# A change to a kernel

A Trainium2 kernel in raw Bass. Each change is traced through the code before it is run; then its result is given, and at the end why.

## The reference

~~~python
import numpy as np
import jax
import jax.numpy as jnp
def _softmax(x, axis=-1):
    return jax.nn.softmax(x, axis=axis)
def _gelu(x):
    return jax.nn.gelu(x, approximate=True)
def _silu(x):
    return jax.nn.silu(x)
def _sigmoid(x):
    return jax.nn.sigmoid(x)
def _layernorm(x, axis=-1, eps=1e-05):
    m = jnp.mean(x, axis=axis, keepdims=True)
    v = jnp.var(x, axis=axis, keepdims=True)
    return (x - m) / jnp.sqrt(v + eps)
def _scatter_add(tgt, idx, src, axis=0):
    return tgt.at[idx].add(src)
def _segment_sum(src, seg, n):
    return jax.ops.segment_sum(src, seg, n)
kernel_name = 'mk_adj_preln_d1_adj_r2_1dba7e'
def setup_inputs(seed: int=0):
    np.random.seed(seed)
    _w = jnp.asarray
    def _rec_inputs():
        import jax
        import jax.numpy as jnp
        _gk = jax.random.key(seed)
        x = -0.0002928 + 1 * jax.random.normal(jax.random.fold_in(_gk, 1), (4096, 256), jnp.float32)
        _a = jax.random.bernoulli(jax.random.fold_in(_gk, 2), 0.000488281, (4096, 4096))
        _a = jnp.logical_or(_a, jnp.swapaxes(_a, -1, -2))
        _a = jnp.logical_or(_a, jnp.eye(4096, dtype=bool))
        _af = _a.astype(jnp.float32)
        _af = _af * jax.random.uniform(jax.random.fold_in(_gk, 3), (4096, 4096), jnp.float32, 0.05, 1)
        adj = _af
        return (x, adj)
    x, adj = _rec_inputs()
    def _L0_gnn_setup():
        import jax, jax.numpy as jnp
        import numpy as np
        N = 4096
        DIN = 256
        DOUT = 256
        key = jax.random.key(seed)
        k1, k2, k3 = jax.random.split(key, 3)
        x = jax.random.normal(k1, (N, DIN), dtype=jnp.float32)
        adj = jax.random.uniform(k2, (N, N), dtype=jnp.float32)
        W = jax.random.normal(k3, (DIN, DOUT), dtype=jnp.float32) * (1.0 / np.sqrt(DIN))
        b = jnp.zeros((DOUT,), dtype=jnp.float32)
        return {'x': x, 'adj': adj, 'W': W, 'b': b}
    _L0_gnn_all = _L0_gnn_setup()
    _L0_gnn_in = {k: v for k, v in _L0_gnn_all.items() if k in ('W', 'b')}
    del _L0_gnn_all
    return {'x': x, 'adj': adj, 'L0_gnn_W': _L0_gnn_in['W'], 'L0_gnn_b': _L0_gnn_in['b']}
def reference(x, adj, L0_gnn_W, L0_gnn_b):
    import jax
    import jax.numpy as jnp
    def _L0_gnn_ref(x, adj, W, b):
        import jax, jax.numpy as jnp
        import numpy as np
        N = 4096
        DIN = 256
        DOUT = 256
        rowsum = adj.sum(axis=1)
        d_inv_sqrt = jnp.where(rowsum > 0, rowsum ** (-0.5), 0.0)
        normalized_adj = d_inv_sqrt[:, None] * adj * d_inv_sqrt[None, :]
        support = normalized_adj @ x
        out = support @ W + b
        return jax.nn.relu(out)
    h = jnp.maximum(_layernorm(x, axis=-1), 0.0)
    x = x + _L0_gnn_ref(h, adj, L0_gnn_W, L0_gnn_b)
    return x
_drawn_inputs = setup_inputs
def setup_inputs(seed=0):
    import zlib
    import numpy as np
    out = dict(_drawn_inputs(seed))
    spreads = {'L0_gnn_b': (0.0, 0.1)}
    factors = {}
    for name, (base, spread) in spreads.items():
        noise = np.random.default_rng([zlib.crc32(name.encode()), seed]).standard_normal(out[name].shape)
        drawn = base * np.exp(spread * noise) if base else spread * noise
        out[name] = jnp.asarray(drawn.astype(out[name].dtype))
    for name, factor in factors.items():
        out[name] = (out[name] * factor).astype(out[name].dtype)
    return out
~~~

## The kernel

This version passes the check below.

~~~python
from contextlib import ExitStack
import numpy as np
import concourse.bass as bass
from concourse import mybir
ALU = mybir.AluOpType
ACT = mybir.ActivationFunctionType
AX = mybir.AxisListType
F32 = mybir.dt.float32
BF16 = mybir.dt.bfloat16
F32R = mybir.dt.float32r
P = 128
QN = 4
R = 32
BANK = 512
DMA = 16
EPS = 1e-5
TINY = float(np.finfo(np.float32).tiny)
def at_least(eng, sem, value):
    if not isinstance(value, int) or value > 0:
        eng.wait_ge(sem, value)
def build(nc, x, adj, w, b, out):
    N, D = x.shape
    SPAN = N // QN
    NT = SPAN // R
    TG = 4
    NS = NT // TG
    GW = TG * R
    KD = D // P
    XP = 4
    XT = NT // XP
    AR = 4
    RING = 4
    SUMMED = 5
    WHOLE = 3
    QA = QN - 1
    FIRST_TAKES = 6
    SPLIT = 1
    BUSY = 4
    D_AT = 2
    LAG = 4
    adj_rows = adj.rearrange("(q t r) c -> t r q c", q=QN, r=R)
    x_rows = x.rearrange("(q t r) f -> q r t f", q=QN, r=R)
    out_rows = out.rearrange("(q t r) f -> t q r f", q=QN, r=R)
    def left_groups(T):
        return TG * (T * (T - 1) // 2 + T)
    def left_end(n):
        T, s = divmod(n, TG)
        return left_groups(T) + (s + 1) * T
    PAIRS = TG * (NS - 1) // 2
    def pair(u):
        i, s = divmod(u, TG)
        if i < NS // 2 - 1:
            return (NS - 2 - i, s), (i, s)
        return (i, 2 * s), (i, 2 * s + 1)
    def right_groups(u):
        return left_groups(NS) + NS * u
    def place(k):
        if k < TG:
            return NT - TG + k
        T, s = pair((k - TG) // 2)[k % 2]
        return TG * T + s
    def group_end(k):
        if k < TG:
            return left_groups(NS) - TG + k + 1
        u = (k - TG) // 2
        return right_groups(u + 1) if k % 2 else right_groups(u) + NS - 1 - pair(u)[0][0]
    def finished(groups):
        return sum(group_end(k) + LAG <= groups for k in range(NT)) if groups > left_groups(NS) else 0
    with ExitStack() as ctx:
        def sb(name, shape, dt=F32):
            return ctx.enter_context(nc.sbuf_tensor(name, shape, dt))
        def ps(name, shape):
            return ctx.enter_context(nc.psum_tensor(name, shape, F32))
        def sem(name):
            return ctx.enter_context(nc.semaphore(name))
        w_sb = sb("w_sb", [P, KD, D])
        b_sb = sb("b_sb", [P, D])
        ident = sb("ident", [P, P])
        same_r = sb("same_r", [P, P])
        own_q = sb("own_q", [P, QN])
        minus_half = sb("minus_half", [P, XT])
        stats = sb("stats", [P, NT, 6])
        mean2 = sb("mean2", [P, XT])
        mean_dif = sb("mean_dif", [P, XT])
        mean_dif2 = sb("mean_dif2", [P, XT])
        m2 = sb("m2", [P, XT])
        m2_eps = sb("m2_eps", [P, XT])
        mean = sb("mean", [P, NT])
        var = sb("var", [P, NT])
        rstd = sb("rstd", [P, NT])
        natural = [sb(f"natural{s}", [P, QN, SPAN]) for s in range(TG)]
        diag = [sb(f"diag{s}", [P, TG, P]) for s in range(TG)]
        at = [sb(f"at{k}", [P, TG, P]) for k in range(RING)]
        hi = [sb(f"hi{k}", [P, TG, P], F32R) for k in range(RING)]
        lo = [sb(f"lo{k}", [P, TG, P], F32R) for k in range(RING)]
        part_sum = sb("part_sum", [P, NT, QN])
        own_part = sb("own_part", [P, QN])
        row_sum = sb("row_sum", [P, 1])
        row_safe = [sb(f"row_safe{e}", [P, 1]) for e in range(2)]
        row_pos = [sb(f"row_pos{e}", [P, 1]) for e in range(2)]
        row_pow = [sb(f"row_pow{e}", [P, 1]) for e in range(2)]
        d = sb("d", [P, NT])
        G = sb("G", [P, NT, 2, D], F32R)
        acc = sb("acc", [P, NT, D])
        x_again = sb("x_again", [P, TG, D])
        result = [sb(f"result{s}", [P, D]) for s in range(TG)]
        def half(k, i):
            return at[k][:, 2 * i:2 * i + 2, :].rearrange("p t r -> p (t r)")
        centred = [half(j // 2, j % 2) for j in range(AR)]
        hT = [half(2 + j // 2, j % 2) for j in range(AR)]
        hi_total, total = w_sb[:, 0, :], w_sb[:, 1, :]
        junk = [x_again[:, 2 * i:2 * i + 2, :].rearrange("p s f -> p (s f)").bitcast(BF16) for i in range(2)]
        bank = ps("bank", [P, TG, BANK])
        ps_hT = [ps(f"ps_hT{j}", [P, BANK]) for j in range(AR)]
        ps_sum = ps_hT
        x_landed = [sem(f"x_landed{c}") for c in range(XP)]
        x_again_landed = [sem(f"x_again_landed{s}") for s in range(TG)]
        w_landed = sem("w_landed")
        b_landed = sem("b_landed")
        consts_made = sem("consts_made")
        stats_made = sem("stats_made")
        mean_ready = sem("mean_ready")
        rstd_ready = sem("rstd_ready")
        centred_ready = sem("centred_ready")
        hT_made = sem("hT_made")
        hT_ready = sem("hT_ready")
        hw_made = sem("hw_made")
        hw_ready = sem("hw_ready")
        natural_landed = [sem(f"natural_landed{s}") for s in range(TG)]
        quarter_summed = sem("quarter_summed")
        last_summed = sem("last_summed")
        diag_moved = sem("diag_moved")
        sum_made = sem("sum_made")
        own_summed = sem("own_summed")
        sum_ready = sem("sum_ready")
        pow_done = sem("pow_done")
        d_ready = sem("d_ready")
        G_ready = sem("G_ready")
        at_ready = sem("at_ready")
        hi_ready = sem("hi_ready")
        lo_ready = sem("lo_ready")
        lo_ready2 = sem("lo_ready2")
        group_used = sem("group_used")
        G_hi_made = sem("G_hi_made")
        hi_saved = sem("hi_saved")
        acc_saved = sem("acc_saved")
        hi_totalled = sem("hi_totalled")
        bank_taken = sem("bank_taken")
        biased_ready = sem("biased_ready")
        result_ready = sem("result_ready")
        stored = [sem(f"stored{s}") for s in range(TG)]
        pool_step = sem("pool_step")
        block = ctx.enter_context(nc.Block())
        def rows_of(eng, groups):
            if groups and 2 * groups % RING == 0:
                with eng.Fori(0, 2) as h:
                    for e in range(2):
                        yield 2 * h + e, e * groups
            else:
                for s in range(TG):
                    yield s, s * groups
        def at_free(k, i):
            return k - (2 * RING if i < TG else RING) + 1
        def right_part(slot, first, W):
            flat = natural[slot][:, :, :].rearrange("p q c -> p (q c)")
            return flat[:, first * QN * GW:(first + W) * QN * GW].rearrange("p (q c) -> p q c", q=QN)
        def looped_pairs(eng):
            for i in range(NS // 2):
                if i < NS // 2 - 1:
                    with eng.Fori(0, 2) as h:
                        for e in range(2):
                            yield TG * i + 2 * h + e, TG * i + e, e
                else:
                    for e in range(2):
                        yield TG * i + e, TG * i + e, e
        @block.sync
        def _(sp):
            for c in range(XP):
                for q in range(QN):
                    sp.dma_start(acc[q * R:(q + 1) * R, c * XT:(c + 1) * XT, :],
                                 x_rows[q, :, c * XT:(c + 1) * XT, :]).then_inc(x_landed[c], DMA)
                if c == 0:
                    sp.dma_start(w_sb[:, :, :], w.rearrange("(k p) n -> p k n", p=P)).then_inc(w_landed, DMA)
            for n in range(NT):
                s = n % TG
                if n >= TG:
                    sp.wait_ge(quarter_summed, QA * (n - TG + 1))
                    sp.wait_ge(last_summed, QA * (n - TG + 1))
                    sp.wait_ge(diag_moved, n - TG + 1)
                    if n >= 2 * TG:
                        sp.wait_ge(at_ready, left_end(n - TG) - TG * (n // TG - 1))
                for q in range(QN):
                    sp.dma_start(natural[s][q * R:(q + 1) * R, :, :],
                                 adj_rows[n, :, :, q * SPAN:(q + 1) * SPAN]).then_inc(natural_landed[s], DMA)
            sp.dma_start(b_sb[:, :], b.partition_broadcast(P)).then_inc(b_landed, DMA)
            def load_pair(u):
                first = 0
                for T, s in pair(u):
                    W = NS - 1 - T
                    for q in range(QN):
                        sp.dma_start(right_part(u % TG, first, W)[q * R:(q + 1) * R],
                                     adj_rows[TG * T + s, :, :, q * SPAN + GW * (T + 1):(q + 1) * SPAN]
                                     ).then_inc(natural_landed[u % TG], DMA)
                    first += W
            def load_x(k):
                for q in range(QN):
                    sp.dma_start(x_again[q * R:(q + 1) * R, k % TG, :], x_rows[q, :, place(k), :]).then_inc(
                        x_again_landed[k % TG], DMA)
            def store(k):
                sp.wait_ge(result_ready, k + 1)
                for q in range(QN):
                    sp.dma_start(out_rows[place(k), q], result[k % TG][q * R:(q + 1) * R, :]).then_inc(
                        stored[k % TG], DMA)
                if k + TG < NT:
                    load_x(k + TG)
            k = 0
            for u in range(PAIRS):
                free = left_end(NT - TG + u) if u < TG else right_groups(u - TG + 1)
                diagonal = NT - TG if u < TG else NT
                for k in range(k, finished(free - 1)):
                    store(k)
                k = finished(free - 1)
                if u < TG:
                    sp.wait_ge(quarter_summed, QA * (NT - TG + u + 1))
                    sp.wait_ge(last_summed, QA * (NT - TG + u + 1))
                    sp.wait_ge(diag_moved, NT - TG + u + 1)
                sp.wait_ge(at_ready, free - diagonal)
                load_pair(u)
                if u == 1:
                    sp.wait_ge(quarter_summed, QA * NT)
                    for f in range(TG):
                        load_x(f)
            for k in range(k, NT):
                store(k)
            for s in range(TG):
                sp.wait_ge(stored[s], QN * DMA * (NT // TG))
        @block.scalar
        def _(act):
            def sum_quarter(n, q):
                if q == 0:
                    act.wait_ge(natural_landed[n % TG], QN * DMA * (n // TG + 1))
                if q == 0:
                    at_least(act, quarter_summed, QA * n)
                elif q == 1:
                    at_least(act, last_summed, QA * min(n, WHOLE))
                else:
                    act.wait_ge(quarter_summed, QA * n + q - 1)
                nc.scalar.activation(junk[q % 2], natural[n % TG][:, q, :], ACT.Copy,
                                     accum_out=part_sum[:, n, q:q + 1]).then_inc(
                                         *((quarter_summed, 1) if q < QA else (last_summed, QA)))
            def take_hw(t):
                if t % XT == 0:
                    act.wait_ge(rstd_ready, t // XT + 1)
                act.wait_ge(hw_made, t + 1)
                nc.scalar.activation(acc[:, t, :], bank[:, t % AR, 0:D], ACT.Copy,
                                     scale=rstd[:, t:t + 1]).then_inc(hw_ready, 1)
            def round_group(k, diagonal):
                act.wait_ge(at_ready, k - diagonal + 1)
                at_least(act, group_used, k - RING + 1)
                nc.scalar.copy(hi[k % RING][:, :, :], at[k % RING][:, :, :]).then_inc(hi_ready, 1)
            def round_diag(k, n):
                act.wait_ge(diag_moved, n + 1)
                at_least(act, group_used, k - RING + 1)
                nc.scalar.copy(hi[k % RING][:, :, :], diag[n % TG][:, :, :]).then_inc(hi_ready, 1)
            for t in range(FIRST_TAKES):
                take_hw(t)
            t = FIRST_TAKES
            for n in range(SUMMED):
                for q in range(QN if n < WHOLE else QA):
                    take_hw(t)
                    t += 1
                    sum_quarter(n, q)
            for t in range(t, NT):
                take_hw(t)
            k = 0
            for n in range(NT):
                T, s = divmod(n, TG)
                if T >= 1:
                    act.wait_ge(group_used, left_groups(T) - TG + s + 1)
                    nc.scalar.copy(acc[:, n - TG, :], bank[:, s, 0:D]).then_inc(hi_saved, 1)
                quarters = list(range(QA)) if SUMMED <= n + 1 < NT else []
                for g in range(T):
                    round_group(k, TG * T)
                    k += 1
                    if T >= BUSY and quarters:
                        sum_quarter(n + 1, quarters.pop(0))
                if s == TG - 1:
                    for j in range(TG):
                        round_diag(k, TG * T + j)
                        k += 1
                for q in quarters:
                    sum_quarter(n + 1, q)
            for k in range(k, right_groups(PAIRS)):
                round_group(k, NT)
        @block.gpsimd
        def _(pool):
            step = [0]
            def then(ins):
                step[0] += 1
                ins.then_inc(pool_step, 1)
                pool.wait_ge(pool_step, step[0])
            then(nc.gpsimd.memset(minus_half[:, :], -0.5))
            then(nc.gpsimd.memset(ident[:, :], 0.0))
            then(nc.gpsimd.memset(same_r[:, :], 0.0))
            then(nc.gpsimd.memset(own_q[:, :], 0.0))
            then(nc.gpsimd.affine_select(out=ident[:, :], in_=ident[:, :], compare_op=ALU.not_equal, fill=1.0,
                                         base=0, pattern=[[-1, P]], channel_multiplier=1))
            for q in range(QN):
                v = same_r[:, :].rearrange("p (a r) -> p a r", a=QN)
                then(nc.gpsimd.affine_select(out=v, in_=v, compare_op=ALU.not_equal, fill=1.0,
                                             base=-q * R, pattern=[[0, QN], [-1, R]], channel_multiplier=1))
                then(nc.gpsimd.memset(own_q[q * R:(q + 1) * R, q:q + 1], 1.0))
            pool.sem_inc(consts_made, 1)
            for c in range(XP):
                tiles = slice(c * XT, (c + 1) * XT)
                st = stats[:, tiles, :]
                pool.wait_ge(stats_made, (c + 1) * XT)
                then(nc.gpsimd.tensor_tensor(out=mean2[:, :], in0=st[:, :, 1], in1=st[:, :, 4], op=ALU.add))
                nc.gpsimd.tensor_scalar(mean[:, tiles], mean2[:, :], 0.5, None, ALU.mult).then_inc(mean_ready, 1)
                then(nc.gpsimd.tensor_tensor(out=mean_dif[:, :], in0=st[:, :, 1], in1=st[:, :, 4], op=ALU.subtract))
                nc.gpsimd.tensor_tensor(out=m2[:, :], in0=st[:, :, 2], in1=st[:, :, 5], op=ALU.add)
                then(nc.gpsimd.tensor_tensor(out=mean_dif2[:, :], in0=mean_dif[:, :], in1=mean_dif[:, :], op=ALU.mult))
                nc.gpsimd.tensor_scalar(m2_eps[:, :], m2[:, :], 1.0 / D, EPS, ALU.mult, ALU.add)
                then(nc.gpsimd.tensor_scalar(mean_dif2[:, :], mean_dif2[:, :], 0.25, None, ALU.mult))
                then(nc.gpsimd.tensor_tensor(out=var[:, tiles], in0=mean_dif2[:, :], in1=m2_eps[:, :], op=ALU.add))
                nc.gpsimd.tensor_tensor(out=rstd[:, tiles], in0=var[:, tiles],
                                        in1=minus_half[:, :], op=ALU.pow).then_inc(rstd_ready, 1)
            def subtract(k, slot, src):
                pool.wait_ge(hi_ready, k + 1)
                at_least(pool, group_used, k - RING + 1)
                nc.gpsimd.tensor_tensor(out=lo[slot][:, SPLIT:, :], in0=src[slot][:, SPLIT:, :],
                                        in1=hi[slot][:, SPLIT:, :].bitcast(F32),
                                        op=ALU.subtract).then_inc(lo_ready2, 1)
            for T in range(NS):
                for i, (s, j0) in enumerate(rows_of(pool, T)):
                    n = TG * T + s
                    for g in range(max(T, 1)):
                        if g < T:
                            subtract(left_groups(T) + s * T + g, (j0 + g) % RING, at)
                        if g == min(D_AT, max(T - 1, 0)):
                            at_least(pool, d_ready, n - 1)
                            pool.wait_ge(sum_ready, n + 1)
                            nc.gpsimd.tensor_tensor(out=row_pow[i % 2][:, :], in0=row_safe[i % 2][:, :],
                                                    in1=minus_half[:, 0:1], op=ALU.pow).then_inc(pow_done, 1)
                            pool.wait_ge(pow_done, n + 1)
                            nc.gpsimd.tensor_tensor(out=d[:, bass.ds(n, 1)], in0=row_pow[i % 2][:, :],
                                                    in1=row_pos[i % 2][:, :], op=ALU.mult).then_inc(d_ready, 1)
                for j in range(TG):
                    subtract(left_groups(T) + TG * T + j, j, diag)
            for u, _, _ in looped_pairs(pool):
                for j in range(NS):
                    subtract(right_groups(u) + j, j % RING, at)
        @block.vector
        def _(dve):
            def moments(i):
                for j in range(AR):
                    t = AR * i + j
                    nc.vector.bn_stats(stats[:, t, :], acc[:, t, :]).then_inc(stats_made, 1)
            def centre(i):
                for j in range(AR):
                    t = AR * i + j
                    at_least(dve, hT_made, t - AR + 1)
                    nc.vector.tensor_scalar(centred[j], acc[:, t, :], mean[:, bass.ds(t, 1)],
                                            0.0, ALU.subtract, ALU.max).then_inc(centred_ready, 1)
            def move_hT(i):
                for j in range(AR):
                    t = AR * i + j
                    dve.wait_ge(hT_made, t + 1)
                    at_least(dve, hw_made, t - AR + 1)
                    nc.vector.tensor_copy(hT[j], ps_hT[j][:, 0:D]).then_inc(hT_ready, 1)
            def move_diag(n):
                T, s = divmod(n, TG)
                dve.wait_ge(natural_landed[s], QN * DMA * (T + 1))
                if T >= 1:
                    dve.wait_ge(lo_ready, left_groups(T) - TG + s + 1)
                    dve.wait_ge(lo_ready2, left_groups(T) - TG + s + 1)
                nc.vector.transpose(diag[s][:, :, :].rearrange("p t (q r) -> p q t r", q=QN),
                                    natural[s][:, :, T * GW:(T + 1) * GW].rearrange("p q (t c) -> p q t c", c=R)
                                    ).then_inc(diag_moved, 1)
            dve.wait_ge(x_landed[0], QN * DMA)
            moments(0)
            moments(1)
            dve.wait_ge(x_landed[1], QN * DMA)
            moments(2)
            dve.wait_ge(mean_ready, 1)
            centre(0)
            centre(1)
            moments(3)
            move_hT(0)
            for c in range(1, XP):
                dve.wait_ge(mean_ready, c + 1)
                if c + 1 < XP:
                    dve.wait_ge(x_landed[c + 1], QN * DMA)
                with dve.Fori(c * XT // AR, (c + 1) * XT // AR) as i:
                    centre(i)
                    if c + 1 < XP:
                        moments(i + XT // AR)
                    move_hT(i - 1)
                if c == 1:
                    move_diag(0)
                    move_diag(1)
            move_diag(2)
            move_hT(NT // AR - 1)
            move_diag(3)
            def subtract(k, src=at):
                slot = k % RING
                dve.wait_ge(hi_ready, k + 1)
                at_least(dve, group_used, k - RING + 1)
                nc.vector.tensor_tensor(out=lo[slot][:, 0:SPLIT, :], in0=src[slot][:, 0:SPLIT, :],
                                        in1=hi[slot][:, 0:SPLIT, :].bitcast(F32),
                                        op=ALU.subtract).then_inc(lo_ready, 1)
            def move(k, i, src):
                at_least(dve, lo_ready, at_free(k, i))
                at_least(dve, lo_ready2, at_free(k, i))
                nc.vector.transpose(at[k % RING][:, :, :].rearrange("p t (q r) -> p q t r", q=QN),
                                    src.rearrange("p q (t c) -> p q t c", c=R)).then_inc(at_ready, 1)
            def row_sums(n):
                dve.wait_ge(sum_made, n + 1)
                at_least(dve, sum_ready, n)
                nc.vector.tensor_tensor_reduce(
                    out=own_part[:, :], in0=ps_sum[n if n < TG else n % 2][:, 0:QN], in1=own_q[:, :], scale=1.0,
                    scalar=0.0, op0=ALU.mult, op1=ALU.add,
                    accum_out=row_sum[:, :]).then_inc(own_summed, 1)
                dve.wait_ge(own_summed, n + 1)
                at_least(dve, d_ready, n - 1)
                nc.vector.tensor_scalar(row_safe[n % 2][:, :], row_sum[:, :], TINY, None, ALU.max)
                nc.vector.tensor_scalar(row_pos[n % 2][:, :], row_sum[:, :], 0.0, None,
                                        ALU.is_gt).then_inc(sum_ready, 1)
            dve.wait_ge(consts_made, 1)
            dve.wait_ge(last_summed, QA * WHOLE)
            def sum_last(n):
                T, s = divmod(n, TG)
                dve.wait_ge(natural_landed[s], QN * DMA * (T + 1))
                nc.vector.tensor_reduce(out=part_sum[:, n, QA:QN], in_=natural[s][:, QA, :], op=ALU.add,
                                        axis=AX.X).then_inc(last_summed, QA)
            def make_G(n):
                if n < TG:
                    dve.wait_ge(hw_ready, n + 1)
                dve.wait_ge(d_ready, n + 1)
                nc.vector.tensor_scalar(G[:, n, 0, :], acc[:, n, :], d[:, n:n + 1], None,
                                        ALU.mult).then_inc(G_hi_made, 1)
                dve.wait_ge(G_hi_made, n + 1)
                nc.vector.scalar_tensor_tensor(
                    out=G[:, n, 1, :], in0=acc[:, n, :], scalar=d[:, n:n + 1],
                    in1=G[:, n, 0, :].bitcast(F32), op0=ALU.mult, op1=ALU.subtract).then_inc(G_ready, 1)
            for n in range(TG):
                if n >= WHOLE:
                    sum_last(n)
                row_sums(n)
                if n > 0:
                    make_G(n - 1)
            make_G(TG - 1)
            dve.wait_ge(hw_ready, NT)
            k = 0
            for n in range(TG - 1, NT):
                T, s = divmod(n, TG)
                if T >= 1:
                    for g in range(T):
                        move(k, s * T + g, natural[s][:, :, g * GW:(g + 1) * GW])
                        if g == 0:
                            dve.wait_ge(hi_saved, n - TG + 1)
                            nc.vector.tensor_tensor(out=acc[:, n - TG, :], in0=acc[:, n - TG, :],
                                                    in1=bank[:, s, D:2 * D], op=ALU.add).then_inc(acc_saved, 1)
                        if g > 0:
                            subtract(k - 1)
                        k += 1
                        if g == min(D_AT, T - 1):
                            row_sums(n)
                    if T < BUSY or s == TG - 1:
                        subtract(k - 1)
                if n + 1 < NT and (s < TG - 1 or T >= BUSY):
                    sum_last(n + 1)
                if T >= BUSY and s < TG - 1:
                    subtract(k - 1)
                if s < TG - 1:
                    move_diag(n + 1)
                if T >= 1:
                    make_G(n)
                if s == TG - 1:
                    for j in range(TG):
                        subtract(k, diag)
                        k += 1
                    if n + 1 < NT:
                        if T < BUSY:
                            sum_last(n + 1)
                        move_diag(n + 1)
            def finish(k):
                t, s = place(k), k % TG
                dve.wait_ge(group_used, group_end(k))
                if k < TG:
                    nc.vector.tensor_copy(hi_total, bank[:, s, 0:D]).then_inc(hi_totalled, 1)
                else:
                    nc.vector.tensor_tensor(out=hi_total, in0=bank[:, s, 0:D], in1=acc[:, t, :],
                                            op=ALU.add).then_inc(hi_totalled, 1)
                dve.wait_ge(hi_totalled, k + 1)
                nc.vector.tensor_tensor(out=total, in0=bank[:, s, D:2 * D], in1=hi_total,
                                        op=ALU.add).then_inc(bank_taken, 1)
                dve.wait_ge(bank_taken, k + 1)
                at_least(dve, stored[s], QN * DMA * (k // TG))
                nc.vector.scalar_tensor_tensor(out=result[s][:, :], in0=total, scalar=d[:, t:t + 1],
                                               in1=b_sb[:, :], op0=ALU.mult, op1=ALU.add).then_inc(biased_ready, 1)
                dve.wait_ge(biased_ready, k + 1)
                dve.wait_ge(x_again_landed[s], QN * DMA * (k // TG + 1))
                nc.vector.scalar_tensor_tensor(out=result[s][:, :], in0=result[s][:, :], scalar=0.0,
                                               in1=x_again[:, s, :], op0=ALU.max, op1=ALU.add).then_inc(result_ready, 1)
            dve.wait_ge(acc_saved, NT - TG)
            dve.wait_ge(b_landed, DMA)
            for u in range(PAIRS):
                slot = u % TG
                dve.wait_ge(natural_landed[slot], QN * DMA * (NT // TG + 2 * (u // TG + 1)))
                first = 0
                for T, s in pair(u):
                    W = NS - 1 - T
                    for g in range(W):
                        move(k, k - left_groups(NS), right_part(slot, first, W)[:, :, g * GW:(g + 1) * GW])
                        if k > left_groups(NS):
                            subtract(k - 1)
                        k += 1
                        for f in range(finished(k - 1), finished(k)):
                            finish(f)
                    first += W
            subtract(k - 1)
            for f in range(finished(k), NT):
                finish(f)
        @block.tensor
        def _(pe):
            def transpose_rows(i):
                for j in range(AR):
                    t = AR * i + j
                    pe.wait_ge(centred_ready, t + 1)
                    at_least(pe, hT_ready, t - AR + 1)
                    for f in range(KD):
                        last = nc.tensor.transpose(ps_hT[j][:, f * P:(f + 1) * P], centred[j][:, f * P:(f + 1) * P],
                                                   ident[:, :])
                    last.then_inc(hT_made, 1)
            def project(i):
                for j in range(AR):
                    t = AR * i + j
                    pe.wait_ge(hT_ready, t + 1)
                    at_least(pe, hw_ready, t - AR + 1)
                    for f in range(KD):
                        last = nc.tensor.matmul(bank[:, j, 0:D], hT[j][:, f * P:(f + 1) * P], w_sb[:, f, :],
                                                start=(f == 0), stop=(f == KD - 1))
                    last.then_inc(hw_made, 1)
            pe.wait_ge(consts_made, 1)
            pe.wait_ge(w_landed, DMA)
            transpose_rows(0)
            transpose_rows(1)
            project(0)
            with pe.Fori(1, NT // AR - 1) as i:
                transpose_rows(i + 1)
                project(i)
            def add_up(n, slot):
                pe.wait_ge(quarter_summed, QA * (n + 1))
                pe.wait_ge(last_summed, QA * (n + 1))
                nc.tensor.matmul(ps_sum[slot][:, 0:QN], same_r[:, :], part_sum[:, n, :],
                                 start=True, stop=True).then_inc(sum_made, 1)
            pe.wait_ge(hT_ready, NT)
            for n in range(WHOLE):
                add_up(n, n)
            project(NT // AR - 1)
            for n in range(WHOLE, TG):
                add_up(n, n)
            def multiply(k, slot, s, g, first, last):
                pe.wait_ge(hi_ready, k + 1)
                for j in range(TG):
                    nc.tensor.matmul(bank[:, s, :], hi[slot][:, j, :],
                                     G[:, g * TG + j, :, :].rearrange("p a f -> p (a f)"),
                                     start=(first and j == 0), stop=False)
                pe.wait_ge(lo_ready, k + 1)
                for j in range(TG):
                    if j == SPLIT:
                        pe.wait_ge(lo_ready2, k + 1)
                    mm = nc.tensor.matmul(bank[:, s, D:2 * D], lo[slot][:, j, :], G[:, g * TG + j, 0, :],
                                          start=False, stop=(last and j == TG - 1))
                mm.then_inc(group_used, 1)
            pe.wait_ge(hw_ready, NT)
            for T in range(NS):
                for i, (s, j0) in enumerate(rows_of(pe, T) if T else ()):
                    n = TG * T + s
                    pe.wait_ge(own_summed, n - 1)
                    add_up(n, i % 2)
                    pe.wait_ge(acc_saved, n - TG + 1)
                    for g in range(T):
                        multiply(left_groups(T) + s * T + g, (j0 + g) % RING, s, g, g == 0, False)
                pe.wait_ge(G_ready, TG * (T + 1))
                for s in range(TG):
                    multiply(left_groups(T) + TG * T + s, s, s, T, T == 0, True)
            for u, static_u, e in looped_pairs(pe):
                j = 0
                for part, (T, _) in enumerate(pair(static_u)):
                    pe.wait_ge(bank_taken, 2 * u + part + 1)
                    for g in range(NS - 1 - T):
                        multiply(right_groups(u) + j, j % RING, 2 * e + part, T + 1 + g, g == 0, g == NS - 2 - T)
                        j += 1
INPUTS = ["x", "adj", "L0_gnn_W", "L0_gnn_b"]
def kernel(**inputs):
    import concourse.bacc as bacc
    from concourse.bass_utils import run_bass_kernel_spmd
    nc = bacc.Bacc("TRN2", target_bir_lowering=False, num_devices=1)
    arrays, args = {}, []
    for name in INPUTS:
        a = np.ascontiguousarray(inputs[name])
        arrays[f"in_{name}"] = a
        args.append(nc.dram_tensor(f"in_{name}", a.shape, mybir.dt.from_np(a.dtype), kind="ExternalInput").ap())
    out = nc.dram_tensor("out", arrays["in_x"].shape, F32, kind="ExternalOutput").ap()
    build(nc, *args, out)
    r = run_bass_kernel_spmd(nc, [arrays], core_ids=[0])
    return r.results[0]["out"]
~~~

## The check

Each version is built for the chip and then run in the instruction-level simulator with its race detector on. The run must end, and the outputs must be finite and agree with the reference within bounds. A version can fail by a data race, a semaphore race, a deadlock, NaN or inf, wrong values, a read of memory that it has not written, or a refusal by the build. The simulator fills memory that was never written with NaN and refuses most reads of bytes that still belong to an earlier tile.

## Change 1, to the kernel above

~~~diff
--- before.py
+++ after.py
@@ -33,7 +33,8 @@
     SUMMED = 5
     WHOLE = 3
     QA = QN - 1
-    FIRST_TAKES = 6
+    TAKEN = 2
+    FIRST_TAKES = 4
     SPLIT = 1
     BUSY = 4
     D_AT = 2
@@ -119,13 +120,13 @@
         b_landed = sem("b_landed")
         consts_made = sem("consts_made")
         stats_made = sem("stats_made")
-        mean_ready = sem("mean_ready")
         rstd_ready = sem("rstd_ready")
         centred_ready = sem("centred_ready")
         hT_made = sem("hT_made")
         hT_ready = sem("hT_ready")
         hw_made = sem("hw_made")
         hw_ready = sem("hw_ready")
+        hw_ready2 = sem("hw_ready2")
         natural_landed = [sem(f"natural_landed{s}") for s in range(TG)]
         quarter_summed = sem("quarter_summed")
         last_summed = sem("last_summed")
@@ -254,6 +255,7 @@
                 act.wait_ge(hw_made, t + 1)
                 nc.scalar.activation(acc[:, t, :], bank[:, t % AR, 0:D], ACT.Copy,
                                      scale=rstd[:, t:t + 1]).then_inc(hw_ready, 1)
+            takes = [t for t in range(NT) if t % AR < TAKEN]
             def round_group(k, diagonal):
                 act.wait_ge(at_ready, k - diagonal + 1)
                 at_least(act, group_used, k - RING + 1)
@@ -262,16 +264,15 @@
                 act.wait_ge(diag_moved, n + 1)
                 at_least(act, group_used, k - RING + 1)
                 nc.scalar.copy(hi[k % RING][:, :, :], diag[n % TG][:, :, :]).then_inc(hi_ready, 1)
-            for t in range(FIRST_TAKES):
+            for t in takes[:FIRST_TAKES]:
                 take_hw(t)
-            t = FIRST_TAKES
+            i = FIRST_TAKES
             for n in range(SUMMED):
                 for q in range(QN if n < WHOLE else QA):
-                    take_hw(t)
-                    t += 1
                     sum_quarter(n, q)
-            for t in range(t, NT):
-                take_hw(t)
+                    if i < len(takes):
+                        take_hw(takes[i])
+                    i += 1
             k = 0
             for n in range(NT):
                 T, s = divmod(n, TG)
@@ -311,12 +312,19 @@
                                              base=-q * R, pattern=[[0, QN], [-1, R]], channel_multiplier=1))
                 then(nc.gpsimd.memset(own_q[q * R:(q + 1) * R, q:q + 1], 1.0))
             pool.sem_inc(consts_made, 1)
+            def centre(i):
+                for j in range(AR):
+                    t = AR * i + j
+                    at_least(pool, hT_made, t - AR + 1)
+                    nc.gpsimd.tensor_scalar(centred[j], acc[:, t, :], mean[:, t:t + 1],
+                                            0.0, ALU.subtract, ALU.max).then_inc(centred_ready, 1)
             for c in range(XP):
                 tiles = slice(c * XT, (c + 1) * XT)
                 st = stats[:, tiles, :]
                 pool.wait_ge(stats_made, (c + 1) * XT)
                 then(nc.gpsimd.tensor_tensor(out=mean2[:, :], in0=st[:, :, 1], in1=st[:, :, 4], op=ALU.add))
-                nc.gpsimd.tensor_scalar(mean[:, tiles], mean2[:, :], 0.5, None, ALU.mult).then_inc(mean_ready, 1)
+                then(nc.gpsimd.tensor_scalar(mean[:, tiles], mean2[:, :], 0.5, None, ALU.mult))
+                centre(c * XT // AR)
                 then(nc.gpsimd.tensor_tensor(out=mean_dif[:, :], in0=st[:, :, 1], in1=st[:, :, 4], op=ALU.subtract))
                 nc.gpsimd.tensor_tensor(out=m2[:, :], in0=st[:, :, 2], in1=st[:, :, 5], op=ALU.add)
                 then(nc.gpsimd.tensor_tensor(out=mean_dif2[:, :], in0=mean_dif[:, :], in1=mean_dif[:, :], op=ALU.mult))
@@ -325,6 +333,7 @@
                 then(nc.gpsimd.tensor_tensor(out=var[:, tiles], in0=mean_dif2[:, :], in1=m2_eps[:, :], op=ALU.add))
                 nc.gpsimd.tensor_tensor(out=rstd[:, tiles], in0=var[:, tiles],
                                         in1=minus_half[:, :], op=ALU.pow).then_inc(rstd_ready, 1)
+                centre(c * XT // AR + 1)
             def subtract(k, slot, src):
                 pool.wait_ge(hi_ready, k + 1)
                 at_least(pool, group_used, k - RING + 1)
@@ -356,12 +365,6 @@
                 for j in range(AR):
                     t = AR * i + j
                     nc.vector.bn_stats(stats[:, t, :], acc[:, t, :]).then_inc(stats_made, 1)
-            def centre(i):
-                for j in range(AR):
-                    t = AR * i + j
-                    at_least(dve, hT_made, t - AR + 1)
-                    nc.vector.tensor_scalar(centred[j], acc[:, t, :], mean[:, bass.ds(t, 1)],
-                                            0.0, ALU.subtract, ALU.max).then_inc(centred_ready, 1)
             def move_hT(i):
                 for j in range(AR):
                     t = AR * i + j
@@ -377,31 +380,33 @@
                 nc.vector.transpose(diag[s][:, :, :].rearrange("p t (q r) -> p q t r", q=QN),
                                     natural[s][:, :, T * GW:(T + 1) * GW].rearrange("p q (t c) -> p q t c", c=R)
                                     ).then_inc(diag_moved, 1)
+            def take_hw(i):
+                for j in range(TAKEN, AR):
+                    t = AR * i + j
+                    dve.wait_ge(hw_made, t + 1)
+                    nc.vector.tensor_scalar(acc[:, t, :], bank[:, j, 0:D], rstd[:, bass.ds(t, 1)], None,
+                                            ALU.mult).then_inc(hw_ready2, 1)
             dve.wait_ge(x_landed[0], QN * DMA)
             moments(0)
             moments(1)
             dve.wait_ge(x_landed[1], QN * DMA)
             moments(2)
-            dve.wait_ge(mean_ready, 1)
-            centre(0)
-            centre(1)
+            move_hT(0)
             moments(3)
-            move_hT(0)
+            move_hT(1)
             for c in range(1, XP):
-                dve.wait_ge(mean_ready, c + 1)
+                dve.wait_ge(rstd_ready, c)
                 if c + 1 < XP:
                     dve.wait_ge(x_landed[c + 1], QN * DMA)
                 with dve.Fori(c * XT // AR, (c + 1) * XT // AR) as i:
-                    centre(i)
                     if c + 1 < XP:
                         moments(i + XT // AR)
-                    move_hT(i - 1)
-                if c == 1:
-                    move_diag(0)
-                    move_diag(1)
-            move_diag(2)
-            move_hT(NT // AR - 1)
-            move_diag(3)
+                    take_hw(i - 2)
+                    move_hT(i)
+                move_diag(c - 1)
+            dve.wait_ge(rstd_ready, XP)
+            take_hw(NT // AR - 2)
+            move_diag(TG - 1)
             def subtract(k, src=at):
                 slot = k % RING
                 dve.wait_ge(hi_ready, k + 1)
@@ -428,14 +433,15 @@
                                         ALU.is_gt).then_inc(sum_ready, 1)
             dve.wait_ge(consts_made, 1)
             dve.wait_ge(last_summed, QA * WHOLE)
+            def hw_made_by(n):
+                dve.wait_ge(hw_ready, n // AR * TAKEN)
+                dve.wait_ge(hw_ready2, n // AR * (AR - TAKEN))
             def sum_last(n):
                 T, s = divmod(n, TG)
                 dve.wait_ge(natural_landed[s], QN * DMA * (T + 1))
                 nc.vector.tensor_reduce(out=part_sum[:, n, QA:QN], in_=natural[s][:, QA, :], op=ALU.add,
                                         axis=AX.X).then_inc(last_summed, QA)
             def make_G(n):
-                if n < TG:
-                    dve.wait_ge(hw_ready, n + 1)
                 dve.wait_ge(d_ready, n + 1)
                 nc.vector.tensor_scalar(G[:, n, 0, :], acc[:, n, :], d[:, n:n + 1], None,
                                         ALU.mult).then_inc(G_hi_made, 1)
@@ -443,6 +449,7 @@
                 nc.vector.scalar_tensor_tensor(
                     out=G[:, n, 1, :], in0=acc[:, n, :], scalar=d[:, n:n + 1],
                     in1=G[:, n, 0, :].bitcast(F32), op0=ALU.mult, op1=ALU.subtract).then_inc(G_ready, 1)
+            hw_made_by(TG)
             for n in range(TG):
                 if n >= WHOLE:
                     sum_last(n)
@@ -450,7 +457,8 @@
                 if n > 0:
                     make_G(n - 1)
             make_G(TG - 1)
-            dve.wait_ge(hw_ready, NT)
+            take_hw(NT // AR - 1)
+            hw_made_by(NT)
             k = 0
             for n in range(TG - 1, NT):
                 T, s = divmod(n, TG)
@@ -537,7 +545,10 @@
                 for j in range(AR):
                     t = AR * i + j
                     pe.wait_ge(hT_ready, t + 1)
-                    at_least(pe, hw_ready, t - AR + 1)
+                    if j < TAKEN:
+                        at_least(pe, hw_ready, (i - 1) * TAKEN + j + 1)
+                    else:
+                        at_least(pe, hw_ready2, (i - 1) * (AR - TAKEN) + j - TAKEN + 1)
                     for f in range(KD):
                         last = nc.tensor.matmul(bank[:, j, 0:D], hT[j][:, f * P:(f + 1) * P], w_sb[:, f, :],
                                                 start=(f == 0), stop=(f == KD - 1))
@@ -574,7 +585,8 @@
                     mm = nc.tensor.matmul(bank[:, s, D:2 * D], lo[slot][:, j, :], G[:, g * TG + j, 0, :],
                                           start=False, stop=(last and j == TG - 1))
                 mm.then_inc(group_used, 1)
-            pe.wait_ge(hw_ready, NT)
+            pe.wait_ge(hw_ready, NT // AR * TAKEN)
+            pe.wait_ge(hw_ready2, NT // AR * (AR - TAKEN))
             for T in range(NS):
                 for i, (s, j0) in enumerate(rows_of(pe, T) if T else ()):
                     n = TG * T + s
~~~

### Trace

1. The diff, hunk by hunk.
 - Constants: `TAKEN = 2`, `FIRST_TAKES = 4` (was 6).
 - Semaphores: `mean_ready` removed, `hw_ready2` added.
 - ACT: `takes` lists tiles with t % 4 < 2. The loop now calls `sum_quarter` first and `take_hw` second, and the tail loop of takes is gone.
 - Pool: gains `centre`, which reads `acc` and `mean` and writes `centred` (halves of `at[0]`, `at[1]`). The mean is now followed by a pool_step wait.
 - DVE: loses `centre`, gains `take_hw` on `bank[:, 2..3]` into `acc`, and its prologue is reordered.
 - DVE: `hw_made_by` is added, the wait in `make_G` is removed, and `take_hw(7)` moves after `make_G(3)`.
 - PE: `project` waits on one of two semaphores, and the final wait is split in two.

2. Sizes: NT = 32, AR = 4, XT = 8, XP = 4, QA = 3, WHOLE = 3, SUMMED = 5. `takes` = 0, 1, 4, 5, 8, 9, ..., 28, 29, sixteen entries; index 14 is tile 28 and index 15 is tile 29.

3. Pool `centre`: are its operands ready? `acc` comes by DMA. Pool waits `stats_made` at (c+1)*8, and DVE issues those bn_stats after its `x_landed[c]` wait, so the order carries over. `mean[:, tiles]` is closed by `then(...)`. Overwriting `centred[j]` waits `hT_made` >= t-3, which is the transpose of t-4 complete. Both inputs and the output are SBUF, so Pool touches no PSUM. `tensor_scalar` with a [P,1] scalar has the shape DVE used. This access is ordered.

4. Does anyone overwrite `acc[:, t]` while Pool still reads it? ACT and DVE takes wait `hw_made` >= t+1. That follows project, then `hT_ready`, then `hT_made`, then `centred_ready` >= t+1, which is Pool's own completion. Ordered.

5. DVE prologue, first trips. `move_hT(0)` needs `hT_made` 1..4; Pool's c = 0 needs `stats_made` 8, given by `moments(0)` and `moments(1)`. `moments(3)` brings the count to 16. `move_hT(1)` needs `hw_made` 1..4: PE runs `transpose_rows(1)` (Pool `centre(1)`, `hT_ready` 1..4) and then `project(0)`. No cycle here.

6. Trip i = 2: `moments(4)` covers tiles 16..19 after `x_landed[2]`. `take_hw(0)` takes tiles 2 and 3 with `rstd_ready` >= 1. `move_hT(2)` needs `transpose_rows(2)`, hence Pool `centre(2)` at `stats_made` 16, and `hw_made` 5..8 from `project(1)`. That waits `hw_ready` 1, 2 (ACT tiles 0, 1) and `hw_ready2` 1, 2 (just produced). Trip i = 4: `take_hw(2)` takes tiles 10, 11, with `rstd_ready` >= 2. Trip i = 7: `take_hw(5)` takes tiles 22, 23, with `rstd_ready` >= 3, then `move_hT(7)`. After the loop `take_hw(6)` takes 26, 27 with `rstd_ready` >= 4. All indices agree.

7. `project` counts: for i = 7, j = 0, `hw_ready` >= 13, which is `takes[12]` = tile 24, four tiles before 28. For j = 2, `hw_ready2` >= 13 is tile 26. Bank reuse is covered.

8. ACT's interleave by hand. Before the loop: tiles 0, 1, 4, 5. Then:
 - n = 0, q = 0..3: takes 4..7 (tiles 8, 9, 12, 13).
 - n = 1, q = 0..3: takes 8..11 (tiles 16, 17, 20, 21).
 - n = 2, q = 0: sum, then tile 24. q = 1: sum, then tile 25. q = 2: sum, then `takes[14]` = tile 28. q = 3: sum, then tile 29.

 The question is whether tile 28 can be in PSUM before `sum_quarter(2, 3)` is issued.

9. Tile 28 waits `act.wait_ge(hw_made, t + 1)`, i.e. 29. PE's `with pe.Fori(1, NT // AR - 1) as i:` runs i = 1..6, so with `project(0)` it makes 28 increments. The 29th is the first tile of `project(NT // AR - 1)`, which stands after

 `for n in range(WHOLE): add_up(n, n)`.

 `add_up(2, 2)` waits `quarter_summed` >= 9 and `pe.wait_ge(last_summed, QA * (n + 1))` = 9. `quarter_summed` reaches 9 with (2, 2), already issued. `last_summed` rises by QA = 3 per row: (0, 3) gives 3, (1, 3) gives 6, and 9 needs (2, 3). ACT issues (2, 3) only after its wait for tile 28.

10. Could another engine supply that increment? The only other writer of `last_summed` is DVE's `sum_last`. Its first call is n = 3, behind `dve.wait_ge(last_summed, QA * WHOLE)`, also 9. So DVE waits too. PE's stream is in program order with its wait in front of the `add_up(2)` matmul, so `project(7)` is not reached. The cycle is ACT (needs `hw_made` 29) -> PE (needs `last_summed` 9) -> ACT.

11. Does the earlier code explain why this was safe? It took one tile per quarter starting at 6, with the take before the sum: at (2, 3) ACT took tile 17, and tile 28 fell after all 18 sums. Halving ACT's takes while keeping one per quarter brings tile 28 to the eleventh slot, before the twelfth sum. The removed tail loop was where tile 28 used to be taken.

12. Remaining places. `move_diag(0)`..`(3)` need only `natural_landed`. `hw_made_by(4)` waits 2 and 2, covering tiles 0..3 for `make_G`. `take_hw(7)` needs `project(7)`, which PE issues before `add_up(3)`, so that alone is not a cycle. `pe.wait_ge(hw_ready, 16)` and `hw_ready2` 16 match the totals. Each new semaphore has one incrementing engine.

13. Weighing: no race or unwritten read was found in the prologue, and the operands are legal. The cycle of steps 8 to 10 rests on fixed program order and exact counts, so it holds on every schedule. The forecast is that the run stops with ACT waiting for `hw_made` 29, PE and DVE waiting for `last_summed` 9, and Pool and SP behind them.

Verdict before the run: it deadlocks (chance of passing: 3 in 100).

### Result

The version deadlocked.

~~~text
DeadlockException: Deadlock detected!
simulate(): machine quiescent with 14 timeline(s) still parked — deadlock:
  Core 0: ACT waits for PE, PE waits for ACT.
  The program has branches, so an instruction said to be still to come may never run.
  Core 0: ACT is stuck at I-795 (Activation, kernel.py:256): hw_made (Sem116) is 28 and must be >= 29. PE I-5902 (Matmult, kernel.py:553) would add 1, but comes 3 instructions after I-5898, where PE is stuck; 3 more instructions would add to it.
  Core 0: PE is stuck at I-5898 (Matmult, kernel.py:567): last_summed (Sem124) is 6 and must be >= 9. ACT I-797 (Activation, kernel.py:249) would add 3, but comes 2 instructions after I-795, where ACT is stuck; 29 more instructions would add to it.
  Core 0: SP is stuck at I-101 (EventSemaphore, just before kernel.py:194): last_summed (Sem124) is 6 and must be >= 9. ACT I-797 (Activation,
~~~

## Trying a fix

Steps 8 to 10 found this: ACT I-795 waits for `hw_made` 29 (now 28), while PE I-5898 needs `last_summed` 9 (now 6), due from ACT I-797. `FIRST_TAKES = 4` sets it off; three initial takes put tile 28 after `sum_quarter(2, 3)`, keeping the interleave.

~~~diff
--- before.py
+++ after.py
@@ -35,5 +35,5 @@
     QA = QN - 1
     TAKEN = 2
-    FIRST_TAKES = 4
+    FIRST_TAKES = 3
     SPLIT = 1
     BUSY = 4
~~~

The twelve quarters of rows 0 to 2 are then followed by `takes[3]` to `takes[14]`, so tile 28 comes after (2, 3) and tile 29 after (3, 0). All sixteen takes still fit in eighteen slots. Tile 5 now waits behind (0, 0), which needs only a load without a wait. The risk is a hidden fault in the later hand-over to `take_hw(7)`, but its counts and order agree, so passing is likely. Chance of passing: 88 in 100.

The patched version passed the check.

The run confirms that the patched version ends with agreeing outputs in the simulator; it was not run on a chip. The patch cures the fault and keeps the split of the takes between ACT and DVE. It gives up one initial take: tile 5 now stands behind `sum_quarter(0, 0)`. Another place to mend, not run, is PE's order: `project(NT // AR - 1)` could stand ahead of the `add_up` loop, since it needs no sums.

## Why change 1 failed

The rule comes from the code: a wait must not stand ahead, in its own queue, of work that its increment depends on. Before the change, the take of tile 28 stood after all the loop's sums, which kept to it. The Trainium skill's architecture page says the engines synchronize only through semaphores, so a chip would hang too (not run).

The trace in hindsight. The forecast was right, and by the right cause. Steps 8 to 10 decided it, and the message bears them out; step 11 explains correctly what protected the earlier order. The passing run supports, in the simulator, the closures of steps 3 to 7 and 12, since the patched version keeps the same Pool, DVE and PE code. DVE and Pool waiting behind the cycle, as step 13 says, is likely: the printed message breaks off at SP, whose wait for `last_summed` 9 it does show.

To carry over. When an engine's share of interleaved work is cut but its rate per slot is kept, recount which item falls in each slot. Check that no item waits for a peer that is itself waiting for a later slot of the same queue.
